# Reordering the vector-engine loop that builds the per-tile block numbers and edge offsets, with a small clean-up in the expert ranking code

A Trainium2 kernel in raw Bass, reviewed for correctness before it was run.

## The reference

~~~python
import numpy as np
import jax
import jax.numpy as jnp
def _softmax(x, axis=-1):
    return jax.nn.softmax(x, axis=axis)
def _gelu(x):
    return jax.nn.gelu(x, approximate=True)
def _silu(x):
    return jax.nn.silu(x)
def _sigmoid(x):
    return jax.nn.sigmoid(x)
def _layernorm(x, axis=-1, eps=1e-05):
    m = jnp.mean(x, axis=axis, keepdims=True)
    v = jnp.var(x, axis=axis, keepdims=True)
    return (x - m) / jnp.sqrt(v + eps)
def _scatter_add(tgt, idx, src, axis=0):
    return tgt.at[idx].add(src)
def _segment_sum(src, seg, n):
    return jax.ops.segment_sum(src, seg, n)
kernel_name = 'mk_gnn_ffn_d1_gnn_r16_b48b6b'
def setup_inputs(seed: int=0):
    np.random.seed(seed)
    _w = jnp.asarray
    def _rec_inputs():
        import jax
        import jax.numpy as jnp
        _gk = jax.random.key(seed)
        x = -0.0003713 + 1 * jax.random.normal(jax.random.fold_in(_gk, 1), (3125, 256), jnp.float32)
        _s = jax.random.randint(jax.random.fold_in(_gk, 2), (25000,), 0, 3125, jnp.int32)
        _d = jax.random.randint(jax.random.fold_in(_gk, 3), (25000,), 0, 3125, jnp.int32)
        _loop = jnp.arange(3125, dtype=jnp.int32)
        src = jnp.concatenate([_s, _d, _loop])
        dst = jnp.concatenate([_d, _s, _loop])
        _o = jnp.argsort(dst, stable=True)
        src = src[_o]
        dst = dst[_o]
        edge_attr_256 = -2.25437e-05 + 0.999858 * jax.random.normal(jax.random.fold_in(_gk, 11), (53125, 256), jnp.float32)
        return (x, src, dst, edge_attr_256)
    x, src, dst, edge_attr_256 = _rec_inputs()
    def _L0_gnn_setup():
        import jax, jax.numpy as jnp
        import numpy as np
        N_NODES = 3125
        N_EDGES = 15625
        EMBED_DIM = 256
        LEAKY_SLOPE = 0.01
        LN_EPS = 1e-05
        def _calc_messages(H, E, idx, W, b):
            Hh = H[idx]
            raw = jnp.concatenate([Hh, E, Hh + E, Hh * E], axis=1)
            return raw @ W.T + b
        key = jax.random.key(seed)
        ks = jax.random.split(key, 6)
        d = EMBED_DIM
        H = jax.random.normal(ks[0], (N_NODES, d), dtype=jnp.float32)
        E = jax.random.normal(ks[1], (N_EDGES, d), dtype=jnp.float32)
        ht = jax.random.randint(ks[2], (N_EDGES, 2), 0, N_NODES, dtype=jnp.int32)
        scale = 1.0 / np.sqrt(4 * d)
        W_fwd = jax.random.normal(ks[3], (d, 4 * d), dtype=jnp.float32) * scale
        W_back = jax.random.normal(ks[4], (d, 4 * d), dtype=jnp.float32) * scale
        b_fwd = jnp.zeros((d,), dtype=jnp.float32)
        b_back = jnp.zeros((d,), dtype=jnp.float32)
        gamma = jnp.ones((d,), dtype=jnp.float32)
        beta = jnp.zeros((d,), dtype=jnp.float32)
        return {'H': H, 'E': E, 'ht': ht, 'W_fwd': W_fwd, 'b_fwd': b_fwd, 'W_back': W_back, 'b_back': b_back, 'gamma': gamma, 'beta': beta}
    _L0_gnn_all = _L0_gnn_setup()
    _L0_gnn_in = {k: v for k, v in _L0_gnn_all.items() if k in ('W_fwd', 'b_fwd', 'W_back', 'b_back', 'gamma', 'beta')}
    del _L0_gnn_all
    def _L0_ffn_setup():
        import jax, jax.numpy as jnp
        import numpy as np
        B, K, D = (512, 16, 256)
        E = 32
        H = int(D * 0.25)
        key = jax.random.key(seed)
        ks = jax.random.split(key, 7)
        d_rs = D ** (-0.5)
        h_rs = H ** (-0.5)
        x = jax.random.normal(ks[0], (B, K, D), dtype=jnp.float32)
        router_w = jax.random.uniform(ks[1], (E, D), jnp.float32, -d_rs, d_rs)
        router_b = jax.random.uniform(ks[2], (E,), jnp.float32, -d_rs, d_rs)
        W1 = jax.random.uniform(ks[3], (E, D, H), jnp.float32, -h_rs, h_rs)
        b1 = jax.random.uniform(ks[4], (E, H), jnp.float32, -h_rs, h_rs)
        W2 = jax.random.uniform(ks[5], (E, H, D), jnp.float32, -d_rs, d_rs)
        b2 = jax.random.uniform(ks[6], (E, D), jnp.float32, -d_rs, d_rs)
        return {'x': x, 'router_w': router_w, 'router_b': router_b, 'W1': W1, 'b1': b1, 'W2': W2, 'b2': b2}
    _L0_ffn_all = _L0_ffn_setup()
    _L0_ffn_in = {k: v for k, v in _L0_ffn_all.items() if k in ('router_w', 'router_b', 'W1', 'b1', 'W2', 'b2')}
    del _L0_ffn_all
    return {'x': x, 'src': src, 'dst': dst, 'edge_attr_256': edge_attr_256, 'L0_gnn_W_fwd': _L0_gnn_in['W_fwd'], 'L0_gnn_b_fwd': _L0_gnn_in['b_fwd'], 'L0_gnn_W_back': _L0_gnn_in['W_back'], 'L0_gnn_b_back': _L0_gnn_in['b_back'], 'L0_gnn_gamma': _L0_gnn_in['gamma'], 'L0_gnn_beta': _L0_gnn_in['beta'], 'L0_ffn_router_w': _L0_ffn_in['router_w'], 'L0_ffn_router_b': _L0_ffn_in['router_b'], 'L0_ffn_W1': _L0_ffn_in['W1'], 'L0_ffn_b1': _L0_ffn_in['b1'], 'L0_ffn_W2': _L0_ffn_in['W2'], 'L0_ffn_b2': _L0_ffn_in['b2']}
def reference(x, src, dst, edge_attr_256, L0_gnn_W_fwd, L0_gnn_b_fwd, L0_gnn_W_back, L0_gnn_b_back, L0_gnn_gamma, L0_gnn_beta, L0_ffn_router_w, L0_ffn_router_b, L0_ffn_W1, L0_ffn_b1, L0_ffn_W2, L0_ffn_b2):
    import jax
    import jax.numpy as jnp
    def _L0_gnn_ref(H, E, ht, W_fwd, b_fwd, W_back, b_back, gamma, beta):
        import jax, jax.numpy as jnp
        import numpy as np
        N_NODES = 3125
        N_EDGES = 15625
        EMBED_DIM = 256
        LEAKY_SLOPE = 0.01
        LN_EPS = 1e-05
        def _calc_messages(H, E, idx, W, b):
            Hh = H[idx]
            raw = jnp.concatenate([Hh, E, Hh + E, Hh * E], axis=1)
            return raw @ W.T + b
        n = H.shape[0]
        heads = ht[:, 0]
        tails = ht[:, 1]
        messages_fwd = _calc_messages(H, E, heads, W_fwd, b_fwd)
        messages_back = _calc_messages(H, E, tails, W_back, b_back)
        msg_dst = jnp.concatenate([tails, heads])
        messages = jnp.concatenate([messages_fwd, messages_back], axis=0)
        agg = jax.ops.segment_sum(messages, msg_dst, num_segments=n)
        cnt = jax.ops.segment_sum(jnp.ones((messages.shape[0],), dtype=messages.dtype), msg_dst, num_segments=n)
        agg = agg / jnp.maximum(cnt, 1.0)[:, None]
        x = jax.nn.leaky_relu(agg, LEAKY_SLOPE) + H
        mu = jnp.mean(x, axis=-1, keepdims=True)
        var = jnp.var(x, axis=-1, keepdims=True)
        out = (x - mu) * jax.lax.rsqrt(var + LN_EPS) * gamma + beta
        return out
    def _L0_ffn_ref(x, router_w, router_b, W1, b1, W2, b2):
        import jax, jax.numpy as jnp
        import numpy as np
        B, K, D = (512, 16, 256)
        E = 32
        H = int(D * 0.25)
        xf = x.reshape(-1, D)
        logits = xf @ router_w.T + router_b
        idx = jnp.argmax(logits, axis=-1)
        w1t = jnp.take(W1, idx, axis=0)
        h = jnp.einsum('nd,ndh->nh', xf, w1t) + jnp.take(b1, idx, axis=0)
        h = jax.nn.relu(h)
        w2t = jnp.take(W2, idx, axis=0)
        out = jnp.einsum('nh,nhd->nd', h, w2t) + jnp.take(b2, idx, axis=0)
        out = jax.nn.relu(out)
        return out.reshape(x.shape)
    edge_index_t = jnp.stack([src, dst], axis=1)
    x = x + _L0_gnn_ref(_layernorm(x, axis=-1), edge_attr_256, edge_index_t, L0_gnn_W_fwd, L0_gnn_b_fwd, L0_gnn_W_back, L0_gnn_b_back, L0_gnn_gamma, L0_gnn_beta)
    x = x + _L0_ffn_ref(_layernorm(x, axis=-1)[None], L0_ffn_router_w, L0_ffn_router_b, L0_ffn_W1, L0_ffn_b1, L0_ffn_W2, L0_ffn_b2)[0]
    return x
_drawn_inputs = setup_inputs
def setup_inputs(seed=0):
    import zlib
    import numpy as np
    out = dict(_drawn_inputs(seed))
    spreads = {'L0_gnn_b_fwd': (0.0, 0.376),
     'L0_gnn_b_back': (0.0, 0.339),
     'L0_gnn_gamma': (1.0, 0.2),
     'L0_gnn_beta': (0.0, 0.1)}
    factors = {'L0_ffn_b1': 8.0, 'L0_ffn_b2': 4.555}
    for name, (base, spread) in spreads.items():
        noise = np.random.default_rng([zlib.crc32(name.encode()), seed]).standard_normal(out[name].shape)
        drawn = base * np.exp(spread * noise) if base else spread * noise
        out[name] = jnp.asarray(drawn.astype(out[name].dtype))
    for name, factor in factors.items():
        out[name] = (out[name] * factor).astype(out[name].dtype)
    return out
~~~

## The kernel before

This version passed the check below.

Parts that the change does not touch are left out, as marked.

~~~python
import concourse.bass as bass
from concourse import mybir
from contextlib import ExitStack
F32, I32, U16, BF16 = mybir.dt.float32, mybir.dt.int32, mybir.dt.uint16, mybir.dt.bfloat16
ALU = mybir.AluOpType
ACT = mybir.ActivationFunctionType
AX = mybir.AxisListType
P = 128
N, D = 3125, 256
E = 53125
RP, RC = 125, 425
NBLK = (N + P - 1) // P
TAIL = N - (NBLK - 1) * P
UNROLL = 8
RANKS = 5
RING = 4
TILES = -(-((E + NBLK * (P - 1)) // P) // UNROLL) * UNROLL
GROUPS = TILES // UNROLL
SLOTS = P * TILES
SW = 3 * D + 1
SB = 2 * SW
NX, NH, SLOPE, EPS = 32, 64, 0.01, 1e-5
FT = (N + NX * (P - 1)) // P
ES = 4
W_AT = 2 * D
W_LEN = 2 * NH + D
B1_AT = W_AT + 2 * W_LEN
NONE = -1048576.0
FULL = E // P
XS = 2 * D + 6
DST, KEY, EDGE, SRC, SLOT, NDST = range(6)
SENT = D + 2
TO, FROM = 0, 1
def gnn_ffn(nc, x, src, dst, edge, w_fwd, b_fwd, w_back, b_back, gamma, beta,
# ... lines 35 to 38 left out
    with ctx:
        def sb(name, cols, dt=F32, rows=P):
            return ctx.enter_context(nc.sbuf_tensor(name, [rows, cols], dt))
        def sem(name):
            return ctx.enter_context(nc.semaphore(name))
        def dram(name, shape, dt=F32):
            return nc.dram_tensor(name, shape, dt, kind="Internal").ap()
# ... lines 46 to 62 left out
        NODES_END = at[0]
# ... lines 64 to 75 left out
        EDGES_END = at[0]
        tile_n = carve(TILES)
        tile_b = carve(2 * TILES)
        step_t = carve(TILES)
        delta_t = carve(TILES)
        rows_f = carve(2 * TILES)
        sorted_f = carve(4)
        TILES_END = at[0]
# ... lines 84 to 87 left out
        S = arena[:, :].rearrange("p (b w) -> p b w", b=NBLK)
        w_gnn = sb("w_gnn", 2 * 6 * D)
        rows = sb("rows", 940 + 3 * FT)
        X = sb("X", UNROLL * XS)
        PROH = sb("PROH", RING * (D + 1 + P))
        PR = PROH[:, 0:RING * (D + 1)]
        OH = PROH[:, RING * (D + 1):]
# ... lines 95 to 122 left out
        ST = X[:, 0:2 * 6 * P].rearrange("p (d k n) -> p d k n", d=2, k=6)
# ... lines 124 to 138 left out
        M = w_gnn[:, 0:NX * NBLK]
# ... lines 140 to 146 left out
        ps = [ctx.enter_context(nc.psum_tensor(f"ps{i}", [P, 1024], F32)) for i in range(4)]
# ... lines 148 to 167 left out
        disorder_ready, disorder_sum = sem("disorder_ready"), sem("disorder_sum")
        tb_done, td_done, te_done = sem("tb_done"), sem("td_done"), sem("te_done")
        flag_ready = sem("flag_ready")
        wsum_ready, wt_ready, wt_read = sem("wsum_ready"), sem("wt_ready"), sem("wt_read")
# ... lines 172 to 204 left out
        out_done = [sem(f"out_done{s}") for s in range(4)]
        f_h_ps = [ps[s][:, 512:512 + NH] for s in range(ES)]
        f_hT_ps = [ps[s][0:NH, 512 + NH:512 + NH + P] for s in range(ES)]
        f_o_ps = [ps[s][:, 512 + NH + P:512 + NH + P + D] for s in range(ES)]
        tot_ps = [ps[d][:, 0:NBLK] for d in range(2)]
        base_ps = [ps[d][:, 512:512 + NBLK] for d in range(2)]
        dis_ps = ps[2][:, 512:513]
        DEPTH = 6
        def has(i, lag):
# ... lines 214 to 216 left out
        def _(sp):
            for i, k in ((FROM, src), (TO, dst)):
                sp.dma_start(keys[0:RP, i * RC:(i + 1) * RC],
                             k.rearrange("(p c) -> p c", c=RC)).then_inc(keys_in, 16)
# ... lines 221 to 231 left out
            wr = w_raw.rearrange("p (d o i) -> p d o i", d=2, o=2)
            for i, w in ((TO, w_fwd), (FROM, w_back)):
                sp.dma_start(wr[:, i], w.rearrange("(o p) i -> p o i", p=P)).then_inc(w_in, 16)
            sp.dma_start(from_dram[FULL * P:SLOTS, :].rearrange("(a p) w -> p a w", p=P),
# ... lines 236 to 334 left out
        def _(g):
            g.memset(x_sb.rearrange("p (b d) -> p b d", b=NBLK)[:, NBLK - 1, :], 0.0).then_inc(const_ready, 1)
            g.memset(next_i, 1 << 24).then_inc(const_ready, 1)
            g.iota(iota_f[:, :], pattern=[[1, P]], base=0, channel_multiplier=0,
                   allow_small_or_imprecise_dtypes=True).then_inc(const_ready, 1)
            g.iota(tile_n, pattern=[[1, TILES]], base=0, channel_multiplier=0,
                   allow_small_or_imprecise_dtypes=True).then_inc(const_ready, 1)
            g.memset(ident[:, :], 0.0).then_inc(const_ready, 1)
# ... lines 343 to 444 left out
        def _(a):
# ... lines 446 to 449 left out
            for i in range(6):
                a.wait_ge(wt_ready, i + 1)
                a.activation(w_gnn[:, i * 2 * D:(i + 1) * 2 * D], ps[1 + i % 3][:, 0:2 * D], ACT.Copy).then_inc(wt_read, 1)
            a.wait_ge(flag_ready, 1)
            def one_hot(n, u, key):
# ... lines 455 to 479 left out
            def turn(i):
# ... lines 481 to 492 left out
                if has(i, 0):
                    b = i
                    a.wait_ge(sT_ready[0], b + 2)
                    a.activation(ST[:, 0], ps[0][:, 0:6 * P].rearrange("p (k n) -> p k n", k=6),
                                 ACT.Copy).then_inc(st_copied[0], 1)
                if has(i, 5):
                    b = i - 5
                    a.wait_ge(xT_ready, b + 2)
                    a.wait_ge(logits_ready, b + 1)
                    a.activation(xT, ps[2][:, 512:512 + 2 * P], ACT.Copy).then_inc(xT_copied, 1)
                if has(i, 4):
                    b = i - 4
# ... lines 505 to 513 left out
            def rows_back(k):
                for s in range(ES):
                    a.wait_ge(f_xT, ES * (k + 1) + s + 1)
                    a.activation(xT2[:, s, :], ps[s][:, 0:2 * P], ACT.Copy).then_inc(f_xTc, 1)
            def hidden(k):
                for s in range(ES):
# ... lines 520 to 533 left out
        def _(v):
# ... lines 535 to 539 left out
            v.nop().then_inc(summed, RING)
            v.nop().then_inc(pick_done[TO], 1)
            v.nop().then_inc(st_copied[1], 1)
            v.nop().then_inc(agg_read, 1)
# ... lines 544 to 547 left out
            mt = meta.rearrange("p (c f) -> p c f", f=6)
            tile_f, tend, off = sm(7), sm(14), sm(15)
            cnt = sm(4)
            def ranks_by_src():
# ... lines 552 to 579 left out
            def normalise_and_sum_weights():
# ... lines 581 to 587 left out
                v.wait_ge(stats_done, NBLK)
                for b in range(NBLK):
                    v.bn_aggr(mv[:, 2 * b:2 * b + 2], st6[:, 6 * b:6 * b + 6]).then_inc(stats_done, 1)
                v.wait_ge(stats_done, 2 * NBLK)
                mv2 = mv.rearrange("p (b t) -> p b t", t=2)
                v.tensor_scalar(sm(0, NBLK), mv2[:, :, 1], EPS, None, ALU.add).then_inc(var_ready, 1)
                v.wait_ge(std_ready, 1)
                done(v.reciprocal(sm(0, NBLK), sm(1, NBLK)))
                for b in range(NBLK):
                    v.tensor_scalar(hs[:, b, :], xs[:, b, :], mv2[:, b, 0:1], sm(0, NBLK)[:, b:b + 1],
                                    ALU.subtract, ALU.mult).then_inc(stats_done, 1)
                v.wait_ge(stats_done, 3 * NBLK)
                v.nop().then_inc(h_ready, 1)
                v.wait_ge(w_in, 32)
                wr = w_raw.rearrange("p (d o i) -> p (d o) i", d=2, o=2)
                for part in range(2):
                    w = wr[:, :, part * D:(part + 1) * D]
                    v.tensor_tensor(w, w, wr[:, :, 2 * D:3 * D], ALU.add).then_inc(wsum_ready, 1)
            for d in (FROM, TO):
                kd, bi = (t[0:RP, d * RC:(d + 1) * RC] for t in (keys, blk_i))
                bh = blk_h[0:RP, d * (RC + 1):d * (RC + 1) + RC]
                v.wait_ge(keys_in, 32)
                done(v.tensor_scalar(bi, kd, 7, None, ALU.logical_shift_right))
                done(v.tensor_copy(bh, bi))
                with v.Fori(0, NBLK) as b:
                    v.tensor_scalar(member[0:RP, bass.ds(b * RC, RC)], bh,
                                    iota_f[0:RP, bass.ds(b, 1)], 0.0, ALU.is_equal, ALU.add,
                                    accum_out=cnt[0:RP, bass.ds(b + d * NBLK, 1)]).then_inc(cmp_done[d], 1)
                v.wait_ge(cmp_done[d], NBLK)
                if d == FROM:
                    done(v.tensor_scalar(low_i[0:RP, :], kd, P - 1, None, ALU.bitwise_and))
                    done(v.tensor_scalar(mt[0:RP, :, KEY].bitcast(F32), low_i[0:RP, :], -1.0, None, ALU.mult))
                    done(v.tensor_copy(mt[0:RP, :, SRC], kd))
                else:
                    done(v.tensor_scalar(mt[0:RP, :, NDST].bitcast(F32), kd, -1.0, None, ALU.mult))
                    done(v.tensor_copy(mt[0:RP, :, DST], kd))
                    v.nop().then_inc(meta_ready, 1)
                c25 = slice(d * NBLK, (d + 1) * NBLK)
                v.wait_ge(base_ready, 1 if d == FROM else 2)
                done(v.tensor_scalar(sm(5, dt=I32)[:, c25], tot_ps[d], float(P - 1), None, ALU.add))
                done(v.tensor_scalar(sm(6, dt=I32)[:, c25], sm(5, dt=I32)[:, c25], 7, None, ALU.logical_shift_right))
                done(v.tensor_copy(tile_f[:, c25], sm(6, dt=I32)[:, c25]))
                done(v.tensor_tensor_scan(tend[:, c25], ones_m[:, 0:NBLK], tile_f[:, c25], 0.0, ALU.mult, ALU.add))
                done(v.tensor_tensor(tile_f[:, c25], tend[:, c25], tile_f[:, c25], ALU.subtract))
                done(v.tensor_scalar(tile_f[:, c25], tile_f[:, c25], float(P), -1.0, ALU.mult, ALU.add))
                done(v.tensor_tensor(off[0:RP, c25], base_ps[d][0:RP, :], tile_f[0:RP, c25], ALU.add))
                if d == FROM:
                    done(v.tensor_scalar(sm(8, NBLK), tend[:, c25], float(P), -float(P), ALU.mult, ALU.add))
                    done(v.tensor_scalar(sm(8, NBLK), sm(8, NBLK), 0.0, None, ALU.max))
                    v.tensor_copy(last_row_i[:, :], sm(8, NBLK)[0:1, :]).then_inc(last_known, 1)
                if d == FROM:
                    ranks_by_src()
                    done(v.tensor_copy(mt[0:RP, :, SLOT], pos[0:RP, :]))
                    normalise_and_sum_weights()
            v.wait_ge(next_in, 32)
            nx = next_i[0:RP, :]
            done(v.tensor_scalar(row_i[0:RP, :], nx, 7, None, ALU.logical_shift_right))
            done(v.tensor_tensor(rank[0:RP, 0:RC], row_i[0:RP, :], blk_i[0:RP, TO * RC:(TO + 1) * RC], ALU.is_lt))
            v.tensor_reduce(sorted_f[0:RP, 0:1], rank[0:RP, 0:RC], AX.X, ALU.add).then_inc(disorder_ready, 1)
            v.wait_ge(disorder_sum, 1)
            done(v.tensor_scalar(sorted_f[:, 1:2], dis_ps, 0.0, None, ALU.is_equal))
            in_order = sorted_f[:, 1:2]
            done(v.tensor_copy(flag_i[0:1, :], in_order[0:1, :]))
            sorted_reg = nc.values_load(flag_i[0:1, 0:1], engines=[mybir.EngineType.DVE], min_val=0, max_val=1,
                                        skip_runtime_bounds_check_because="a comparison's 0 or 1")
            with v.If(sorted_reg == 0):
                u_steps = [0]
                def u_done(ins):
                    u_steps[0] += 1
                    ins.then_inc(u_step, 1)
                    v.wait_ge(u_step, u_steps[0])
                edge_slots(TO, u_done)
                u_done(v.tensor_copy(slot_id[0:RP, :], pos[0:RP, :]))
            v.nop().then_inc(slots_ready, 1)
            tbv = tile_b.rearrange("p (d t) -> p t d", d=2)
            done(v.memset(tile_b, 0.0))
            done(v.memset(delta_t, 0.0))
            done(v.tensor_tensor_scan(sm(8, NBLK), ones_m[:, 0:NBLK], tot_ps[TO], 0.0, ALU.mult, ALU.add))
            done(v.tensor_tensor(sm(8, NBLK), sm(8, NBLK), tot_ps[TO], ALU.subtract))
            done(v.tensor_tensor(sm(8, NBLK), sm(8, NBLK), tile_f[:, TO * NBLK:(TO + 1) * NBLK], ALU.subtract))
            done(v.tensor_tensor(sm(9, NBLK - 1), sm(8, NBLK)[:, 1:NBLK], sm(8, NBLK)[:, 0:NBLK - 1], ALU.subtract))
            v.nop().then_inc(tb_done, 1)
            v.nop().then_inc(td_done, 1)
            with v.Fori(1, NBLK) as b1_:
                b = b1_ - 1
                v.wait_ge(tb_done, b1_)
                v.scalar_tensor_tensor(tbv[:, :, FROM], tile_n, tend[:, bass.ds(b + FROM * NBLK, 1)],
                                       tbv[:, :, FROM], ALU.is_ge, ALU.add)
                v.scalar_tensor_tensor(tbv[:, :, TO], tile_n, tend[:, bass.ds(b + TO * NBLK, 1)],
                                       tbv[:, :, TO], ALU.is_ge, ALU.add).then_inc(tb_done, 1)
                v.wait_ge(td_done, b1_)
                v.tensor_scalar(step_t, tile_n, tend[:, bass.ds(b + TO * NBLK, 1)], sm(9, NBLK - 1)[:, bass.ds(b, 1)],
                                ALU.is_ge, ALU.mult).then_inc(te_done, 1)
                v.wait_ge(te_done, b1_)
                v.tensor_tensor(delta_t, delta_t, step_t, ALU.add).then_inc(td_done, 1)
            v.wait_ge(tb_done, NBLK)
            v.wait_ge(td_done, NBLK)
            done(v.tensor_copy(tile_blk_i[:, :], tile_b[0:1, :]))
            done(v.tensor_scalar(first_n[:, :], tbv[:, :, TO], float(P), None, ALU.mult))
            done(v.tensor_scalar(step_t, tile_n, float(P), -1.0, ALU.mult, ALU.add))
            done(v.tensor_scalar(delta_t, delta_t, sm(8, NBLK)[:, 0:1], None, ALU.add))
            done(v.tensor_tensor(delta_t, delta_t, step_t, ALU.add))
            done(v.tensor_scalar(first_e[:, :], delta_t, in_order, None, ALU.mult))
            rf = rows_f.rearrange("p (t f) -> p t f", f=2)
            done(v.tensor_scalar(rf[:, :, 0], delta_t, float(E - P), None, ALU.min))
            done(v.tensor_scalar(step_t, tile_n, float(P), None, ALU.mult))
            done(v.tensor_tensor(delta_t, rf[:, :, 0], step_t, ALU.subtract))
            done(v.tensor_scalar(delta_t, delta_t, float(SLOTS), in_order, ALU.add, ALU.mult))
            done(v.tensor_tensor(rf[:, :, 1], delta_t, step_t, ALU.add))
            done(v.tensor_copy(tile_rows_i[:, :], rows_f[0:1, :]))
            v.nop().then_inc(flag_ready, 1)
            done(v.memset(arena[:, EDGES_END:TILES_END], 0.0))
            v.wait_ge(tables_done, 1)
            v.wait_ge(linear_out, 16)
            done(v.memset(arena[:, SCATTERED:], 0.0))
            v.wait_ge(zeroed, 3)
            AHEAD = 2
            def product(d, k, u):
                if u >= UNROLL:
                    k, u = k + 1, u - UNROLL
                n = k * UNROLL + u
                if d == TO and u % 2 == 0:
                    pair = k * (UNROLL // 2) + u // 2
                    v.wait_ge(key_done, n + 2)
                    v.scalar_tensor_tensor(outside[:, :], key_blk[:, u:u + 2], P - 0.5, key_blk[:, u:u + 2],
                                           ALU.add, ALU.mult).then_inc(outside_done, 1)
                    v.wait_ge(outside_done, pair + 1)
                    v.tensor_scalar(away[:, :], outside[:, :], 0.0, float(1 << 20), ALU.is_gt,
                                    ALU.mult).then_inc(away_done, 1)
                    v.wait_ge(away_done, pair + 1)
                    v.tensor_tensor(slot_to[:, u:u + 2], away[:, :], Xi[:, u:u + 2, 2 * D + SLOT],
                                    ALU.add).then_inc(slot_known[u // 2], 16)
                v.wait_ge(mm_done, n + UNROLL - RING + 1)
                v.wait_ge(got[u], 16 * k + 16)
                if d == TO:
                    v.wait_ge(edges_in[u], 16 * k + 16)
                v.tensor_tensor(PRv[:, u % RING, 0:D], Xv[:, u, 0:D], Xv[:, u, D:2 * D],
                                ALU.mult).then_inc(prod_ready, 1)
            def sums_of(d, k, last):
                _, blocks = nc.values_load_multi_w_load_instructions(
                    tile_blk_i[0:1, bass.ds(k * UNROLL, UNROLL)], engines=[mybir.EngineType.DVE],
                    min_val=0, max_val=NBLK - 1,
                    skip_runtime_bounds_check_because="a count of at most NBLK - 1 comparisons that hold")
                for u in range(UNROLL):
                    if not last or u + AHEAD < UNROLL:
                        product(d, k, u + AHEAD)
                    sums = arena[:, bass.ds(blocks[u] * SB + d * SW, SW)]
                    n = k * UNROLL + u
                    v.wait_ge(mm_done, n + UNROLL + 1)
                    v.wait_ge(summed, n + RING)
                    v.tensor_tensor(sums, sums, ps[u % RING][:, 0:SW], ALU.add).then_inc(summed, 1)
            for d in (TO, FROM):
                for u in range(AHEAD):
                    product(d, d * GROUPS, u)
                with v.Fori(d * GROUPS, (d + 1) * GROUPS - 1) as k:
                    sums_of(d, k, False)
                sums_of(d, (d + 1) * GROUPS - 1, True)
            v.wait_ge(summed, 2 * TILES + RING)
            v.nop().then_inc(loop_done, 1)
            v.wait_ge(rows_in, 16 * 6)
            v.wait_ge(rwT_ready, 1)
            done(v.tensor_copy(rwT, ps[3][:, 512:512 + 2 * NX]))
            v.nop().then_inc(rwT_copied, 1)
            rinv = sm(1, NBLK)
            done(v.tensor_tensor(rinv, S[:, :, SW - 1], S[:, :, 2 * SW - 1], ALU.add))
            done(v.tensor_scalar(rinv, rinv, 1.0, None, ALU.max))
            done(v.reciprocal(rinv, rinv))
            def col(t, c, n=1):
                return t[:, bass.ds(c, n)]
            def turn(i):
                if has(i, 6):
                    b = i - 6
                    b1_ = b + 1 if isinstance(b, int) else v.snap(b + 1)
                    v.wait_ge(picked, b1_)
                    v.wait_ge(logits_ready, b1_ + 1)
                    v.tensor_tensor(lg, ps[3][:, 0:NX], rb_r, ALU.add).then_inc(lg_done, 1)
                    v.wait_ge(const_ready, 15)
                    v.wait_ge(lg_done, b1_)
                    v.max(mx8, lg).then_inc(mx_done, 1)
                    v.wait_ge(const_ready, 15)
                    v.wait_ge(mx_done, b1_)
                    v.max_index(mi8, mx8, lg).then_inc(r_step, 1)
                    v.wait_ge(r_step, b1_)
                    v.tensor_copy(col(eid, b), mi8[:, 0:1]).then_inc(picked, 1)
                if has(i, 1):
                    b = i - 1
                    v.wait_ge(agg_ready, b + 1)
                    v.scalar_tensor_tensor(v_a, bf_r, col(arena, b * SB + SW - 1), ps[2][:, 0:D],
                                           ALU.mult, ALU.add).then_inc(agg_read, 1)
                if has(i, 0):
                    v.wait_ge(sT_ready[1], i + 2)
                    v.tensor_copy(ST[:, 1], ps[1][:, 0:6 * P].rearrange("p (k n) -> p k n", k=6)).then_inc(st_copied[1], 1)
                if has(i, 3):
                    b = i - 3
                    b1_ = b + 1 if isinstance(b, int) else v.snap(b + 1)
                    v.wait_ge(x1_std, b1_)
                    v.reciprocal(sm(17, 1), sm(2, 1)).then_inc(x1_rstd, 1)
                    v.wait_ge(x1_rstd, b1_)
                    v.tensor_scalar(col(arena, b * SB + D, D), col(arena, b * SB, D), sm(12, 1), sm(17, 1),
                                    ALU.subtract, ALU.mult).then_inc(block_done, 1)
                if has(i, 2):
                    b = i - 2
                    b1_ = b + 1 if isinstance(b, int) else v.snap(b + 1)
                    x1 = col(arena, b * SB, D)
                    v.wait_ge(r_std, b1_)
                    v.reciprocal(sm(16, 1), sm(0, 1)).then_inc(r_rstd, 1)
                    v.scalar_tensor_tensor(x1, x1, sm(13, 1), ga_r, ALU.subtract, ALU.mult).then_inc(scaled, 1)
                    v.wait_ge(r_rstd, b1_)
                    v.wait_ge(scaled, b1_)
                    v.scalar_tensor_tensor(x1, x1, sm(16, 1), col(arena, b * SB + 2 * D, D),
                                           ALU.mult, ALU.add).then_inc(x1_done, 1)
                    v.wait_ge(const_ready, 15)
                    v.wait_ge(x1_done, b1_)
                    v.bn_stats(sm(11, 6), x1).then_inc(x1_sum, 1)
                    v.wait_ge(const_ready, 15)
                    v.wait_ge(x1_sum, b1_)
                    v.bn_aggr(sm(12, 2), sm(11, 6)).then_inc(x1_stat, 1)
                if has(i, 1):
                    b = i - 1
                    b1_ = b + 1 if isinstance(b, int) else v.snap(b + 1)
                    at_b = b * SB if isinstance(b, int) else v.snap(b * SB)
                    r = col(arena, at_b, D)
                    v.wait_ge(agg_read, b + 2)
                    v.scalar_tensor_tensor(v_a, bb_r, col(arena, at_b + 2 * SW - 1), v_a,
                                           ALU.mult, ALU.add).then_inc(biased, 1)
                    v.wait_ge(biased, b1_)
                    v.scalar_tensor_tensor(v_a, v_a, SLOPE, v_a, ALU.mult, ALU.max).then_inc(leaky_done, 1)
                    v.wait_ge(xb_ready, b + 2)
                    v.wait_ge(leaky_done, b1_)
                    v.scalar_tensor_tensor(r, v_a, col(rinv, b), col(arena, at_b + D, D),
                                           ALU.mult, ALU.add).then_inc(res_done, 1)
                    v.wait_ge(const_ready, 15)
                    v.wait_ge(res_done, b1_)
                    v.bn_stats(sm(10, 6), r).then_inc(r_sum, 1)
                    v.wait_ge(const_ready, 15)
                    v.wait_ge(r_sum, b1_)
                    v.bn_aggr(sm(13, 2), sm(10, 6)).then_inc(r_stat, 1)
            for i in range(DEPTH):
                turn(i)
            with v.Fori(DEPTH, NBLK) as i:
                turn(i)
            for i in range(NBLK, NBLK + DEPTH + 1):
                turn(i)
            v.wait_ge(picked, NBLK + 1)
            Mv = M.rearrange("p (e b) -> p e b", e=NX)
            ib = iota_f[:, 0:NX].rearrange("p (e a) -> p e a", a=1).broadcast_to([P, NX, NBLK])
            eb = eid.rearrange("p (a b) -> p a b", a=1).broadcast_to([P, NX, NBLK])
            done(v.tensor_tensor(Mv, ib, eb, ALU.is_equal))
            done(v.tensor_reduce(valid, ident[:, 0:TAIL], AX.X, ALU.add))
            done(v.tensor_scalar(Mv[:, :, NBLK - 1], Mv[:, :, NBLK - 1], valid, None, ALU.mult))
            v.nop().then_inc(onehot_ready, 1)
            v.wait_ge(ranks_ready, 1)
            rk_ps, ct_ps = ps[0][:, 0:NX * NBLK], ps[1][:, 0:NX * NBLK]
            half = NX * NBLK // 2
            rk_ps = [ps[0][:, 0:half], ps[0][:, 512:512 + half]]
            ct_ps = [ps[1][:, 0:half], ps[1][:, 512:512 + half]]
            for i in range(2):
                done(v.tensor_copy(R1[:, i * half:(i + 1) * half], ct_ps[i]))
            one = ones_m[:, 0:1].broadcast_to([P, NX * NBLK])
            done(v.tensor_tensor_scan(R2, one, R1, 0.0, ALU.mult, ALU.add))
            ex_c, ex_i, ex_t, ex_e, ex_s, ex_p = ex[0], ex[1].bitcast(I32), ex[2], ex[3], ex[4], ex[5]
            done(v.tensor_reduce(ex_c, R1.rearrange("p (e b) -> p e b", e=NX), AX.X, ALU.add))
            done(v.tensor_scalar(ex_i, ex_c, float(P - 1), None, ALU.add))
            done(v.tensor_scalar(ex_s.bitcast(I32), ex_i, 7, None, ALU.logical_shift_right))
            done(v.tensor_copy(ex_t, ex_s.bitcast(I32)))
            done(v.tensor_tensor_scan(ex_e, ones_m[:, 0:NX], ex_t, 0.0, ALU.mult, ALU.add))
            done(v.tensor_tensor(ex_t, ex_e, ex_t, ALU.subtract))
            done(v.tensor_tensor_scan(ex_s, ones_m[:, 0:NX], ex_c, 0.0, ALU.mult, ALU.add))
            done(v.tensor_tensor(ex_s, ex_s, ex_c, ALU.subtract))
            done(v.scalar_tensor_tensor(ex_p, ex_t, float(P), ex_s, ALU.mult, ALU.subtract))
            done(v.tensor_tensor(R2, R2, R1, ALU.subtract))
            for i in range(2):
                part = R2[:, i * half:(i + 1) * half]
                done(v.tensor_tensor(part, part, rk_ps[i], ALU.add))
            R2v = R2.rearrange("p (e b) -> p e b", e=NX)
            done(v.tensor_tensor(R2v, R2v, ex_p.rearrange("p (e a) -> p e a", a=1).broadcast_to([P, NX, NBLK]), ALU.add))
            done(v.tensor_tensor(R2, R2, M, ALU.mult))
            done(v.tensor_reduce(slot_x, R2.rearrange("p (e b) -> p b e", e=NX), AX.X, ALU.add))
            done(v.tensor_copy(slot_xi, slot_x))
            v.nop().then_inc(slots_x_ready, 1)
            tv = R3.rearrange("p (t e) -> p t e", e=NX - 1)
            done(v.tensor_tensor(tv, iota_f[0:1, 0:FT].rearrange("p (t a) -> p t a", a=1).broadcast_to([1, FT, NX - 1]),
                                 ex_e[0:1, 0:NX - 1].rearrange("p (a e) -> p a e", a=1).broadcast_to([1, FT, NX - 1]),
                                 ALU.is_ge))
            te = tile_e[:, 0:FT]
            done(v.tensor_reduce(te, tv, AX.X, ALU.add))
            ti = tile_ei.rearrange("p (f t) -> p f t", f=3)
            done(v.tensor_copy(ti[:, 0, :], te))
            done(v.tensor_scalar(ti[:, 1, :], ti[:, 0, :], 1, None, ALU.logical_shift_right))
            done(v.tensor_scalar(ti[:, 2, :], ti[:, 0, :], 1, None, ALU.bitwise_and))
            done(v.tensor_scalar(te, ti[:, 1, :], float(SB), None, ALU.mult))
            tp = ti.rearrange("p f t -> p (f t)")[:, 0:2 * FT].rearrange("p (t f) -> p t f", f=2)
            ww = tile_e.rearrange("p (f t) -> p f t", f=2)[:, 1, :]
            done(v.scalar_tensor_tensor(ww, ti[:, 2, :], float(W_LEN), te, ALU.mult, ALU.add))
            done(v.scalar_tensor_tensor(te, ti[:, 2, :], float(NH), te, ALU.mult, ALU.add))
            done(v.tensor_copy(tp[:, :, 0], ww))
            done(v.tensor_copy(tp[:, :, 1], te))
            v.nop().then_inc(tiles_known, 1)
            done(v.memset(hT2[NH:NH + 1, :, :], 1.0))
            v.nop().then_inc(ones_row, 1)
            def expert_tiles(k):
                for s in range(ES):
                    v.wait_ge(f_hT, ES * k + s + 1)
                    v.tensor_copy(hT2[0:NH, s, :], f_hT_ps[s]).then_inc(f_hTc, 1)
                for s in range(ES):
                    v.wait_ge(f_o, ES * k + s + 1)
                    if not isinstance(k, int):
                        v.wait_ge(ys_out[s], 16 * k)
                    v.tensor_scalar(y2[:, s, :], f_o_ps[s], 0.0, None, ALU.max).then_inc(f_oc, 1)
            expert_tiles(0)
            with v.Fori(1, FT // ES) as k:
                expert_tiles(k)
            for b in range(NBLK):
                n = P if b < NBLK - 1 else TAIL
                v.wait_ge(y_in[b % 4], 16 * (b // 4 + 1))
                y = yg[0:n, b % 4, :]
                v.tensor_tensor(y, y, S[0:n, b, 0:D], ALU.add).then_inc(out_ready, 1)
        @block.tensor
        def _(pe):
            pe.nop().then_inc(mm_done, UNROLL)
            pe.nop().then_inc(sT_ready[0], 1)
            pe.nop().then_inc(sT_ready[1], 1)
            pe.nop().then_inc(logits_ready, 1)
            pe.nop().then_inc(xT_ready, 1)
            pe.nop().then_inc(f_xT, ES)
            cnt = sm(4)
            pe.wait_ge(const_ready, 15)
            for d in (FROM, TO):
                pe.wait_ge(cmp_done[d], NBLK)
                nc.tensor.matmul(tot_ps[d], ones_m[0:RP, :], cnt[0:RP, d * NBLK:(d + 1) * NBLK], start=True, stop=True)
                nc.tensor.matmul(base_ps[d], before[0:RP, :], cnt[0:RP, d * NBLK:(d + 1) * NBLK],
                                 start=True, stop=True).then_inc(base_ready, 1)
            pe.wait_ge(disorder_ready, 1)
            nc.tensor.matmul(dis_ps, ones_m[0:RP, :], sorted_f[0:RP, 0:1], start=True, stop=True).then_inc(disorder_sum, 1)
            pe.wait_ge(wsum_ready, 2)
            pe.wait_ge(flag_ready, 1)
            ws = w_raw.rearrange("p (d o i) -> p d o i", d=2, o=2)
            for i in range(6):
                if i >= 3:
                    pe.wait_ge(wt_read, i - 2)
                for j in range(2):
                    d, kk = (2 * i + j) // 6, (2 * i + j) % 6
                    col = kk * P if kk < 4 else (kk + 2) * P
                    for o in range(2):
                        last = nc.tensor.transpose(ps[1 + i % 3][:, (2 * j + o) * P:(2 * j + o + 1) * P],
                                                   ws[:, d, o, col:col + P], ident[:, :])
                last.then_inc(wt_ready, 1)
            pe.wait_ge(wt_read, 6)
            with pe.Fori(0, 2 * GROUPS) as k:
                for u in range(UNROLL):
# ... lines 938 to 940 left out
                    pe.wait_ge(summed, n + 1)
                    acc = ps[u % RING]
                    nc.tensor.matmul(acc[:, 0:512], OHv[:, u % RING, :], Xv[:, u, 0:2 * D], start=True, stop=True)
                    nc.tensor.matmul(acc[:, 512:SW], OHv[:, u % RING, :], PRv[:, u % RING, :], start=True,
# ... lines 945 to 947 left out
            for kk in range(2):
                last = nc.tensor.transpose(ps[3][:, 512 + kk * NX:512 + (kk + 1) * NX],
                                           rw_raw[:, kk * P:(kk + 1) * P], ident[0:NX, 0:NX])
            last.then_inc(rwT_ready, 1)
            pe.wait_ge(rwT_copied, 1)
            def transposes(d, b):
                pe.wait_ge(st_copied[d], b + 1)
                for kk in range(6):
                    last = nc.tensor.transpose(ps[d][:, kk * P:(kk + 1) * P],
                                               stage[:, d * SW + kk * P:d * SW + (kk + 1) * P], ident[:, :])
                last.then_inc(sT_ready[d], 1)
            def products(d, b):
                pe.wait_ge(st_copied[d], b + 2)
                for kk in range(6):
                    last = nc.tensor.matmul(ps[2][:, 0:D], ST[:, d, kk, :],
                                            w_gnn[:, (d * 6 + kk) * D:(d * 6 + kk + 1) * D],
                                            start=(d == 0 and kk == 0), stop=(d == 1 and kk == 5))
                return last
            def turn(i):
# ... lines 967 to 976 left out
                if has(i, 4):
# ... lines 978 to 980 left out
                    for kk in range(2):
                        last = nc.tensor.transpose(ps[2][:, 512 + kk * P:512 + (kk + 1) * P],
                                                   xn_c[:, kk * P:(kk + 1) * P], ident[:, :])
                    last.then_inc(xT_ready, 1)
                if has(i, 5):
# ... lines 986 to 988 left out
                    for kk in range(2):
                        last = nc.tensor.matmul(ps[3][:, 0:NX], xT[:, kk * P:(kk + 1) * P],
                                                rwT[:, kk * NX:(kk + 1) * NX], start=(kk == 0), stop=(kk == 1))
                    last.then_inc(logits_ready, 1)
# ... lines 993 to 1000 left out
            for i in range(2):
                nc.tensor.matmul(ps[0][:, i * 512:i * 512 + half], before[:, :], M[:, i * half:(i + 1) * half],
                                 start=True, stop=True)
                last = nc.tensor.matmul(ps[1][:, i * 512:i * 512 + half], ones_m[:, :], M[:, i * half:(i + 1) * half],
                                        start=True, stop=True)
            last.then_inc(ranks_ready, 1)
# ... lines 1007 to 1009 left out
            def rows_T(k):
                for s in range(ES):
                    pe.wait_ge(xt_in[s], 16 * k + 16)
                    for kk in range(2):
                        last = nc.tensor.transpose(ps[s][:, kk * P:(kk + 1) * P],
                                                   xt2[:, s, kk * P:(kk + 1) * P], ident[:, :])
                    last.then_inc(f_xT, 1)
# ... lines 1017 to 1048 left out
_INS = ['x', 'src', 'dst', 'edge_attr_256', 'L0_gnn_W_fwd', 'L0_gnn_b_fwd', 'L0_gnn_W_back', 'L0_gnn_b_back',
        'L0_gnn_gamma', 'L0_gnn_beta', 'L0_ffn_router_w', 'L0_ffn_router_b', 'L0_ffn_W1', 'L0_ffn_b1',
        'L0_ffn_W2', 'L0_ffn_b2']
def kernel(**inputs):
# ... lines 1053 to 1058 left out
    for name in _INS:
        a = _np.ascontiguousarray(inputs[name])
        arrays[f"in_{name}_dram"] = a
        args.append(nc.dram_tensor(f"in_{name}_dram", a.shape, _mybir.dt.from_np(a.dtype), kind="ExternalInput").ap())
    out = nc.dram_tensor("out_0_dram", (N, D), _mybir.dt.float32, kind="ExternalOutput").ap()
# ... lines 1064 to 1067 left out
~~~

## The change

The loop over node blocks accumulates, for every tile, the block it belongs to (`tile_b`) and the jump in its first edge (`delta_t`). The comparison that produces `step_t` depends on neither running sum, so it moves to the top of the trip. The two `tile_b` updates then run while its result settles, and its completion wait no longer stalls the engine back to back. An assignment of `rk_ps, ct_ps` that the next lines overwrite is dropped.

~~~diff
--- before.py
+++ after.py
@@ -669,17 +669,17 @@
             v.nop().then_inc(tb_done, 1)
             v.nop().then_inc(td_done, 1)
             with v.Fori(1, NBLK) as b1_:
                 b = b1_ - 1
+                v.tensor_scalar(step_t, tile_n, tend[:, bass.ds(b + TO * NBLK, 1)], sm(9, NBLK - 1)[:, bass.ds(b, 1)],
+                                ALU.is_ge, ALU.mult).then_inc(te_done, 1)
                 v.wait_ge(tb_done, b1_)
                 v.scalar_tensor_tensor(tbv[:, :, FROM], tile_n, tend[:, bass.ds(b + FROM * NBLK, 1)],
                                        tbv[:, :, FROM], ALU.is_ge, ALU.add)
                 v.scalar_tensor_tensor(tbv[:, :, TO], tile_n, tend[:, bass.ds(b + TO * NBLK, 1)],
                                        tbv[:, :, TO], ALU.is_ge, ALU.add).then_inc(tb_done, 1)
+                v.wait_ge(te_done, b1_)
                 v.wait_ge(td_done, b1_)
-                v.tensor_scalar(step_t, tile_n, tend[:, bass.ds(b + TO * NBLK, 1)], sm(9, NBLK - 1)[:, bass.ds(b, 1)],
-                                ALU.is_ge, ALU.mult).then_inc(te_done, 1)
-                v.wait_ge(te_done, b1_)
                 v.tensor_tensor(delta_t, delta_t, step_t, ALU.add).then_inc(td_done, 1)
             v.wait_ge(tb_done, NBLK)
             v.wait_ge(td_done, NBLK)
             done(v.tensor_copy(tile_blk_i[:, :], tile_b[0:1, :]))
@@ -836,9 +836,8 @@
             done(v.tensor_reduce(valid, ident[:, 0:TAIL], AX.X, ALU.add))
             done(v.tensor_scalar(Mv[:, :, NBLK - 1], Mv[:, :, NBLK - 1], valid, None, ALU.mult))
             v.nop().then_inc(onehot_ready, 1)
             v.wait_ge(ranks_ready, 1)
-            rk_ps, ct_ps = ps[0][:, 0:NX * NBLK], ps[1][:, 0:NX * NBLK]
             half = NX * NBLK // 2
             rk_ps = [ps[0][:, 0:half], ps[0][:, 512:512 + half]]
             ct_ps = [ps[1][:, 0:half], ps[1][:, 512:512 + half]]
             for i in range(2):
~~~

## The check

The check is the build for the chip, then a run in the instruction-level simulator with its race detector on. The run must end, and the outputs must be finite and agree with the reference within bounds. The ways it can end:

A. it passes
B. a data race: two accesses to the same memory (SBUF, PSUM or DRAM) that nothing orders, a PSUM bank conflict among them
C. a semaphore race: a wait that different increments can meet, or an increment or clear that is not ordered with a wait and can change what the wait sees
D. deadlock or hang: instructions wait on each other for ever, whether the build finds the cycle, the simulator stops, or the run times out
E. NaN or inf turns up in an output or on the way
F. wrong values: finite, but they differ from the reference by more than the check allows
G. a read of memory that was never written or still holds another tile's data, or an access out of bounds
H. the build refuses the kernel: no space, an operand or instruction that the hardware rules do not allow, or a check of the builder such as low-precision accumulation
I. the chip stops the program with an error

## The review, before the run

**Sizes.** `NBLK` is 25, so `v.Fori(1, NBLK)` makes 24 trips. `TILES` is 56300 // 128 = 439, rounded up to 440. `step_t` is therefore one single-buffered region of 440 fp32 columns, rewritten on every trip.

**Semaphore counts.**
- `tb_done` and `td_done` are each preset to 1 by a nop and gain 1 per trip. On entry to trip `b1_` they reach `b1_`, and after the loop 25, which matches `wait_ge(..., NBLK)`.
- `te_done` starts at 0. Trip `b1_` increments it before `v.wait_ge(te_done, b1_)`, so the wait can be met. No wait is circular, and each semaphore still has a single incrementing engine.

**Read after write in one trip.** `step_t` is written, `te_done` is awaited, then `delta_t + step_t` reads it. Safe.

**`delta_t` across trips.** `v.wait_ge(td_done, b1_)` still precedes the `tensor_tensor`. Safe.

**`tbv` across trips.** `v.wait_ge(tb_done, b1_)` still precedes both updates. The FROM update carries no increment, but the TO update issued after it does, as in the passing version. Safe.

**Inputs of the moved instruction.** `tend`, `sm(9)` and the `delta_t` memset are all finished through `done(...)` before the loop. `tile_n` is unchanged from the passing version. The first trip is safe.

**Write after read on `step_t`, from trip 2 on.** This place deserves the least trust.
- Trip 1 ends with `v.tensor_tensor(delta_t, delta_t, step_t, ALU.add).then_inc(td_done, 1)`, which reads all 440 columns. Its completion raises `td_done` to 2.
- Trip 2 now begins with `v.tensor_scalar(step_t, tile_n, ...)`, which overwrites the same columns.
- The only wait that proved the read finished before this write was `v.wait_ge(td_done, 2)`. It used to stand before this write and now stands after the two `tbv` updates.
- The last wait before the new write is trip 1's own `td_done >= 1`, which the nop already met. The `te_done >= 1` wait covers only the earlier write.
- So 23 pairs of read and following write have no semaphore between them. The loop's branch is sequencer work and waits for no vector result.

**Does queue order on the same engine close it?** The Trainium skill's VectorE page says the flush between instructions is not a visibility fence. It also says an instruction is held until earlier ones finish only under certain start-quadrant conditions. Every operand here starts at partition 0 in SBUF, so those conditions do not hold this write back.

The FIFO starts the two in order but does not prove that the read has ended. The rest of the visible vector code orders such reuse through completions. `outside` is rewritten only after `away_done`. `away` is rewritten only after a later instruction's `outside_done`. `mi8` is guarded by `picked`. No unordered reuse of this kind is visible in the passing kernel that would show the detector tolerates one.

In a simulator that executes the queue in order, the values would probably still be right. The likely report is therefore a race on `step_t` in the second trip. The main way to pass is a detector that treats same-engine write after read as ordered by the queue.

**After the loop.** `step_t` is next written after `td_done >= 25`. Safe.

**Removed assignment.** `rk_ps, ct_ps = ps[0][:, 0:NX * NBLK], ...` only built slices, and both names are rebound two lines later. It emitted no instruction. Safe.

**Shapes, dtypes, numerics.** Operands and ALU operations are identical, and only the order changed. There are no new builder constraints, uninitialised reads or out-of-range indices: `b` runs 0 to 23, within `sm(9, NBLK - 1)`.

Chances: A 0.25, B 0.69, C 0.02, D 0.01, E 0.00, F 0.02, G 0.00, H 0.01, I 0.00.

Forecast: B.

## The result

The version failed with a data race.

~~~text
RaceCondition: Single-core race (core 0)
WRITE(arena) without proper synchronization with prior op READ(arena) which is DVE instruction #222, but this WRITE is only synchronized with DVE instructions through #219.
Prior Instruction I-3653 : DVE TensorTensor wait:S[td_done]>=R[DVE_DVE___fori_3624_i_snap_3627] out=[dt.float32@arena_set+29147:[[38450, 128], [1, 440]]] in=[dt.float32@arena_set+29147:[[38450, 128], [1, 440]], dt.float32@arena_set+28707:[[38450, 128], [1, 440]]] op=AluOpType.add  update:S[td_done]++1
Current Instruction I-3629 : DVE TensorScalarPtr out=[dt.float32@arena_set+28707:[[38450, 128], [1, 440]]] in=[dt.float32@arena_set+27387:[[38450, 128], [1, 440]], dt.float32@small_set:R[DVE_tmp_3634][[901, 128], [1, 1]], dt.float32@small_set:R[DVE_tmp_3640][[901, 128], [1, 1]]] op0=AluOpType.is_ge reverse0=False op1=AluOpType.mult reverse1=False apply_transpose=False is_tensor_scalar_addr=False is_scalar_tensor_tensor=False is_tensor_tensor_scan=False negate_second_output=False  update:S[te_done]++1
~~~

## The repair

A later version passed the same check. Against the failing version:

~~~diff
--- before.py
+++ after.py
@@ -664,27 +664,27 @@
             done(v.memset(delta_t, 0.0))
             done(v.tensor_tensor_scan(sm(8, NBLK), ones_m[:, 0:NBLK], tot_ps[TO], 0.0, ALU.mult, ALU.add))
             done(v.tensor_tensor(sm(8, NBLK), sm(8, NBLK), tot_ps[TO], ALU.subtract))
             done(v.tensor_tensor(sm(8, NBLK), sm(8, NBLK), tile_f[:, TO * NBLK:(TO + 1) * NBLK], ALU.subtract))
             done(v.tensor_tensor(sm(9, NBLK - 1), sm(8, NBLK)[:, 1:NBLK], sm(8, NBLK)[:, 0:NBLK - 1], ALU.subtract))
             v.nop().then_inc(tb_done, 1)
             v.nop().then_inc(td_done, 1)
             with v.Fori(1, NBLK) as b1_:
                 b = b1_ - 1
-                v.tensor_scalar(step_t, tile_n, tend[:, bass.ds(b + TO * NBLK, 1)], sm(9, NBLK - 1)[:, bass.ds(b, 1)],
-                                ALU.is_ge, ALU.mult).then_inc(te_done, 1)
                 v.wait_ge(tb_done, b1_)
                 v.scalar_tensor_tensor(tbv[:, :, FROM], tile_n, tend[:, bass.ds(b + FROM * NBLK, 1)],
                                        tbv[:, :, FROM], ALU.is_ge, ALU.add)
+                v.wait_ge(td_done, b1_)
+                v.tensor_scalar(step_t, tile_n, tend[:, bass.ds(b + TO * NBLK, 1)], sm(9, NBLK - 1)[:, bass.ds(b, 1)],
+                                ALU.is_ge, ALU.mult).then_inc(te_done, 1)
                 v.scalar_tensor_tensor(tbv[:, :, TO], tile_n, tend[:, bass.ds(b + TO * NBLK, 1)],
                                        tbv[:, :, TO], ALU.is_ge, ALU.add).then_inc(tb_done, 1)
                 v.wait_ge(te_done, b1_)
-                v.wait_ge(td_done, b1_)
                 v.tensor_tensor(delta_t, delta_t, step_t, ALU.add).then_inc(td_done, 1)
             v.wait_ge(tb_done, NBLK)
             v.wait_ge(td_done, NBLK)
             done(v.tensor_copy(tile_blk_i[:, :], tile_b[0:1, :]))
             done(v.tensor_scalar(first_n[:, :], tbv[:, :, TO], float(P), None, ALU.mult))
             done(v.tensor_scalar(step_t, tile_n, float(P), -1.0, ALU.mult, ALU.add))
             done(v.tensor_scalar(delta_t, delta_t, sm(8, NBLK)[:, 0:1], None, ALU.add))
             done(v.tensor_tensor(delta_t, delta_t, step_t, ALU.add))
             done(v.tensor_scalar(first_e[:, :], delta_t, in_order, None, ALU.mult))
~~~

## Which parts matter

Each of these was run through the same check:

- only the part of the repair at lines 673 to 674 (from `v.tensor_scalar(step_t, tile_n, tend[:, bass.ds(b + TO * NBLK, 1)], sm`) of the failing version: deadlocked ("DeadlockException: Deadlock detected! / simulate(): machine quiescent with 46 timeline(s) still parked — deadlock: /   core 0 I-2734: parked on SemWait { wait: SyncWait { sync_type: semaphore, id: 139, ant_name: Some("wt_ready"), wait_mode: sem_ge_imm, wait_value: Some(1), wait_reg: None }, receive_overhead_ns: 8 }")
- only the part of the repair at lines 678 to 678 (from `v.scalar_tensor_tensor(tbv[:, :, TO], tile_n, tend[:, bass.ds(b + TO *`) of the failing version: failed with a data race ("RaceCondition: Single-core race (core 0) / WRITE(arena) without proper synchronization with prior op WRITE(arena) which is DVE instruction #219, but this WRITE is only synchronized with DVE instructions through #218. / Prior Instruction I-3629 : DVE TensorScalarPtr out=[dt.float32@arena_set+28707:[[38450, 128], [1, 440]]] in=[dt.float32@arena_set+27387:[[38450, 128], [1, 440]], dt.float32@small_set:R[DVE_tmp_3634][[901, 128], [1, 1]], dt.float32@small_set:R[DVE_tmp_3640][[901, 128], [1, 1]]] op0=AluOpType.is_ge reverse0=False op1=AluOpType.mult reverse1=")
- only the part of the repair at lines 681 to 681 (from `v.wait_ge(td_done, b1_)`) of the failing version: failed with a data race, as before
- the repair without its part at lines 673 to 674 (from `v.tensor_scalar(step_t, tile_n, tend[:, bass.ds(b + TO * NBLK, 1)], sm`) of the failing version: failed with a data race ("RaceCondition: Single-core race (core 0) / WRITE(arena) without proper synchronization with prior op WRITE(arena) which is DVE instruction #219, but this WRITE is only synchronized with DVE instructions through #218. / Prior Instruction I-3629 : DVE TensorScalarPtr out=[dt.float32@arena_set+28707:[[38450, 128], [1, 440]]] in=[dt.float32@arena_set+27387:[[38450, 128], [1, 440]], dt.float32@small_set:R[DVE_tmp_3634][[901, 128], [1, 1]], dt.float32@small_set:R[DVE_tmp_3640][[901, 128], [1, 1]]] op0=AluOpType.is_ge reverse0=False op1=AluOpType.mult reverse1=")
- the repair without its part at lines 678 to 678 (from `v.scalar_tensor_tensor(tbv[:, :, TO], tile_n, tend[:, bass.ds(b + TO *`) of the failing version: deadlocked ("DeadlockException: Deadlock detected! / simulate(): machine quiescent with 47 timeline(s) still parked — deadlock: /   core 0 I-2734: parked on SemWait { wait: SyncWait { sync_type: semaphore, id: 139, ant_name: Some("wt_ready"), wait_mode: sem_ge_imm, wait_value: Some(1), wait_reg: None }, receive_overhead_ns: 8 }")
- the repair without its part at lines 681 to 681 (from `v.wait_ge(td_done, b1_)`) of the failing version: passed the check

## Why

**The fault.** `step_t` is one region of 440 columns that every trip overwrites. The change moved `v.tensor_scalar(step_t, tile_n, ...)` to the top of the trip, ahead of `v.wait_ge(td_done, b1_)`. That wait was the proof that the previous trip's `v.tensor_tensor(delta_t, delta_t, step_t, ALU.add).then_inc(td_done, 1)` had finished reading `step_t`.

**How the message comes about.** A trip issues four vector instructions that touch memory:
- the `step_t` write;
- the FROM update;
- the TO update;
- the `delta_t` add.

The code before the loop is the same in the failing version and in the run of line 678 alone. That run reports the write I-3629 as #219, with everything through #218 known finished. There a second `step_t` write follows the first inside trip 1 with no `te_done` wait between them. So #219 is trip 1's `step_t` write, and counting on makes the two updates #220 and #221 and the `delta_t` add #222.

In the failing version trip 1 waits for `te_done >= 1`, which proves #219. Its `tb_done >= 1` and `td_done >= 1` were already met by the nops before the loop. Trip 2 then begins with the write I-3629, and nothing waits before it. The printed instruction carries no wait, while the prior one carries `wait:S[td_done]>=R[...]`. Hence "only synchronized with DVE instructions through #219" against a read at #222. Both operands are `arena_set+28707` with 440 columns, which is `step_t`.

**What repairs it.** Lines 673 to 674 (the early write deleted) and line 678 (`v.wait_ge(td_done, b1_)` and the write inserted before the TO update) are the two halves of one move. From trip 2 on, `td_done >= b1_` can be met only once the previous trip's add has completed, so the write follows the read. This cures the fault; it does not merely silence the check.

The runs show that neither half stands alone:
- **Without the insertion at 678 but with the deletion at 673 to 674,** in two runs, nothing raises `te_done`. In code order the vector engine's `v.wait_ge(te_done, b1_)` stands before its `v.nop().then_inc(flag_ready, 1)`. The tensor engine's `pe.wait_ge(flag_ready, 1)` stands before the transposes that raise `wt_ready`. The scalar engine's `a.wait_ge(wt_ready, i + 1)` comes first in its loop. So scalar waits for tensor, tensor waits for vector, and vector waits for an increment that no longer exists. The message as printed here names only the `wt_ready` waiter among the parked timelines; the rest is read from the code.
- **With the insertion at 678 but without the deletion,** in two runs, `step_t` is written twice per trip. The second write races with the first.

**What does not matter.** The deletion at line 681 removes a second, now redundant `td_done` wait. The repair without it passed, and that deletion alone left the race as before. The dropped `rk_ps, ct_ps` assignment stays dropped in the passing version.

A smaller repair would leave the write at the top and move `v.wait_ge(td_done, b1_)` to just before it (not run).

**Not settled.** The check stopped at the first race, so no run shows whether the values would have differed.

## On a chip

No run on a chip is shown. The Trainium skill's VectorE page says the flush between vector instructions is no visibility fence, and that an instruction that is not held starts earlier, but its measured stale data are reads after writes. A write after a read such as this one could feed the next trip's `step_t` values into `delta_t` if the write overtook the read, and nothing shown settles whether it would.

## The review in hindsight

The review was right in letter, buffer and trip. The deciding step was to match the old `td_done` wait to the reader it protected rather than to `delta_t` alone, and to put numbers on it: the only wait that proved trip 1's read finished before the write was `td_done >= 2`, and it "now stands after the two `tbv` updates". The review also refused to let the order of one engine's queue stand in for completion, and compared the reuse of `outside`, `away` and `mi8` in the passing code. It named as the main way to pass a detector that treats same-engine write after read as ordered, and the run shows that this one does not. Its remark that the values "would probably still be right" was hedged and remains untested.

## What to carry to other kernels

When an instruction moves up past a wait, list everything that wait proved, including that an earlier trip had finished reading the buffer the instruction overwrites. For a single-buffered scratch in a loop, look for a wait before the next write that proves its last reader has finished, even when both run on the same engine. When an instruction that raises a semaphore is moved, move it whole: here a copy left behind raced with the new one, and a lost one left its waiter parked.
